# A change to a kernel

A Trainium2 kernel in raw Bass. Each change is traced through the code before it is run; then its result is given, and at the end why.

## The inputs

From the reference program:

~~~python
kernel_name = 'mk_adaln_d1_jaxref_r8_479349'
_drawn_inputs = setup_inputs
def setup_inputs(seed: int=0):
    np.random.seed(seed)
    _w = jnp.asarray
    def _L0_attn_setup():
        import jax, jax.numpy as jnp
        import numpy as np
        B, S, H = (4, 256, 256)
        key = jax.random.key(seed)
        k1, k2, k3 = jax.random.split(key, 3)
        xav_qkv = float(np.sqrt(6.0 / (H + 3 * H)))
        xav_out = float(np.sqrt(6.0 / (H + H)))
        return {'hidden_states': jax.random.normal(k1, (B, S, H), dtype=jnp.float32), 'w_qkv': jax.random.uniform(k2, (3 * H, H), minval=-xav_qkv, maxval=xav_qkv, dtype=jnp.float32), 'b_qkv': jnp.zeros((3 * H,), dtype=jnp.float32), 'w_out': jax.random.uniform(k3, (H, H), minval=-xav_out, maxval=xav_out, dtype=jnp.float32), 'b_out': jnp.zeros((H,), dtype=jnp.float32)}
    _L0_attn_in = _L0_attn_setup()
    def _L0_ffn_setup():
        import jax, jax.numpy as jnp
        import numpy as np
        GROUP_SIZE = 64
        def ternary_quant(w_fp32, g=GROUP_SIZE):
            w = w_fp32.astype(jnp.bfloat16)
            w_g = w.reshape(-1, g)
            scale = jnp.clip(jnp.mean(jnp.abs(w_g), axis=-1, keepdims=True), 1e-08, None)
            q = jnp.clip(jnp.round(w_g / scale), -1, 1)
            w_hat = (q * scale).reshape(w.shape)
            return w + jax.lax.stop_gradient(w_hat - w)
        def rms_norm(x):
            eps = jnp.finfo(x.dtype).eps.astype(jnp.float32)
            xf = x.astype(jnp.float32)
            inv = jax.lax.rsqrt(jnp.mean(xf * xf, axis=-1, keepdims=True) + eps)
            return (xf * inv).astype(x.dtype)
        key = jax.random.key(seed)
        k1, k2, k3 = jax.random.split(key, 3)
        B, S, D = (2, 256, 256)
        H = 4 * D
        x = jax.random.normal(k1, (B, S, D), dtype=jnp.float32).astype(jnp.bfloat16)
        w_gate_up = jax.random.normal(k2, (2 * H, D), dtype=jnp.float32) * 0.02
        w_proj = jax.random.normal(k3, (D, H), dtype=jnp.float32) * 0.02
        return {'x': x, 'w_gate_up': w_gate_up, 'w_proj': w_proj}
    _L0_ffn_in = _L0_ffn_setup()
    _L0_c = _w((lambda *s: np.random.randn(*s).astype(np.float32) * 0.05)(2, 256))
    _L0_wmod = _w((lambda *s: np.random.randn(*s).astype(np.float32) * 0.05)(256, 6 * 256) * 256 ** (-0.5))
    _d = {'L0_attn_hidden_states': _L0_attn_in['hidden_states'], 'L0_attn_w_qkv': _L0_attn_in['w_qkv'], 'L0_attn_b_qkv': _L0_attn_in['b_qkv'], 'L0_attn_w_out': _L0_attn_in['w_out'], 'L0_attn_b_out': _L0_attn_in['b_out'], 'L0_ffn_w_gate_up': _L0_ffn_in['w_gate_up'], 'L0_ffn_w_proj': _L0_ffn_in['w_proj'], 'L0_c': _L0_c, 'L0_wmod': _L0_wmod}
    _x0 = _d['L0_attn_hidden_states']
    _d['L0_attn_hidden_states'] = jax.random.normal(jax.random.fold_in(jax.random.key(seed), 1), (2, 512, 256), dtype=_x0.dtype)
    del _x0
    return _d
def setup_inputs(seed=0):
    import zlib
    import numpy as np
    out = dict(_drawn_inputs(seed))
    spreads = {'L0_attn_b_qkv': (0.0, 0.333), 'L0_attn_b_out': (0.0, 0.338)}
    factors = {}
    for name, (base, spread) in spreads.items():
        noise = np.random.default_rng([zlib.crc32(name.encode()), seed]).standard_normal(out[name].shape)
        drawn = base * np.exp(spread * noise) if base else spread * noise
        out[name] = jnp.asarray(drawn.astype(out[name].dtype))
    for name, factor in factors.items():
        out[name] = (out[name] * factor).astype(out[name].dtype)
    return out
~~~

## The kernel

This version passes the check below. Parts that the changes do not touch are left out, as marked.

~~~python
import concourse.bass as bass
from concourse import mybir
from contextlib import ExitStack
F32 = mybir.dt.float32
F32R = mybir.dt.float32r
BF16 = mybir.dt.bfloat16
FP16 = mybir.dt.float16
ALU = mybir.AluOpType
ACT = mybir.ActivationFunctionType
AX = mybir.AxisListType
P = 128
B, S, D = 2, 512, 256
HID = 4 * D
TB = S // P
NT = B * TB
DC = D // P
HT = HID // P
GROUP = 64
CH = 1024
NG = CH // GROUP
GU_CHUNKS = 2 * HID * D // (P * CH)
PR_CHUNKS = D * HID // (P * CH)
NCH = GU_CHUNKS + PR_CHUNKS
CT = HT // PR_CHUNKS
STAGE = 4
WARM = [7, 3]
SCALE = 1.0 / 16.0
LN_EPS = 1e-5
RMS_EPS = 2.0 ** -23
MIN_SCALE = 1.0011717677116394e-08
MAGIC = 1.5 * 2.0 ** 23
SPLIT = 1.0 + 2.0 ** -9
SA, CA, GA, SB, CB, GB = range(6)
RATIO_STEPS = 6
# ... lines 35 to 61 stand in the diff
        _ORDER += [("z2T", 1, 0, 4), ("z2T", 1, 1, 5)]
    if _u in W_T_AFTER_HIDDEN:
# ... lines 64 to 66 left out
for _n in range(NT):
# ... lines 68 to 77 left out
def build(nc, x_d, wqkv_d, bqkv_d, wout_d, bout_d, wgu_d, wpr_d, c_d, wmod_d, out_d):
    ctx = ExitStack()
    with ctx:
        attention = ExitStack()
        def sb(name, shape, dt=F32, scope=ctx):
            return scope.enter_context(nc.sbuf_tensor(name, shape, dt))
        def sem(name):
            return ctx.enter_context(nc.semaphore(name))
# ... lines 86 to 96 left out
        modc = sb("modc", [P, 6, DC, B])
        gabs = sb("gabs", [P, DC, B])
        gsgn = sb("gsgn", [P, DC, B])
        cbo = sb("cbo", [P, DC])
# ... lines 101 to 103 left out
        gaB = sb("gaB_sb", [P, B, D])
        gcbB = sb("gcbB_sb", [P, B, D])
# ... lines 106 to 111 stand in the diff
        mv = sb("mv", [P, NT, 2])
        stats2 = sb("stats2", [P, NT, 6])
        mv2 = sb("mv2", [P, NT, 2])
# ... lines 115 to 119 left out
        rowmax = sb("rowmax", [P, NT])
        smax = sb("smax", [P, NT])
        nbias = sb("nbias", [P, NT])
        rsum = sb("rsum", [P, NT])
        rinv = sb("rinv", [P, NT])
# ... lines 125 to 127 left out
        wq = sb("wq", [P, NCH, CH], BF16)
        gsum = sb("gsum", [P, NCH, NG])
        gscale = sb("gscale", [P, NCH, NG], BF16)
        ginv = sb("ginv", [P, NCH, NG])
        quant = sb("quant", [P, 2, CH], FP16)
# ... lines 133 to 152 stand in the diff
        sg = sb("sg", [P, 2, S])
        g32 = sb("g32", [P, 2, S])
# ... lines 155 to 160 left out
        d_x = [sem(f"d_x{k}") for k in range(2 * B)]
        d_wqk, d_wv, d_wout = sem("d_wqk"), sem("d_wv"), sem("d_wout")
        d_modA, d_modG, d_modB = sem("d_modA"), sem("d_modG"), sem("d_modB")
        d_w = [sem(f"d_w{k}") for k in range(NCH)]
# ... lines 165 to 167 left out
        s_dve = sem("s_dve")
# ... lines 169 to 176 left out
        s_cbo = sem("s_cbo")
        s_res = sem("s_res")
# ... lines 179 to 203 stand in the diff
        s_tern = sem("s_tern")
        s_wT = sem("s_wT")
# ... lines 206 to 214 left out
        def written(eng, *use):
            k, n = USES[use]
            eng.wait_ge(bank_written[k], n + 1)
            return bank[k]
        def reader_done(name, *at):
            if name in ("S", "PT", "PV", "V", "gate", "up", "Y", "ms"):
# ... lines 221 to 227 stand in the diff
                    "woT": (s_woT, 1), "vecs": (s_vecs, 1), "M": (s_M, 1), "cbo": (s_cbo, 1),
                    "gaB": (s_B, 1), "gcbB": (s_B, 2), "gbB": (s_B, 3)}[name]
# ... lines 230 to 233 left out
        def _(sp):
# ... lines 235 to 238 left out
            def load_x(b):
                for half in range(2):
                    i = TB // 2 * half
                    sp.dma_start(x[:, b * TB + i:b * TB + i + 2, :].rearrange("p i d -> p (i d)"),
                                 x_v[b, :, i * D:(i + 2) * D]).then_inc(d_x[2 * b + half], 16)
# ... lines 244 to 250 left out
            sp.dma_start(wmod[:, :, 2 * D:3 * D], wmod_v[:, :, 2 * D:3 * D]).then_inc(d_modG, 16)
# ... lines 252 to 270 left out
        def _(pool):
# ... lines 272 to 280 left out
            def link(ins):
                chain[0] += 1
                ins.then_inc(s_pool, 1)
                pool.wait_ge(s_pool, chain[0])
# ... lines 285 to 290 left out
            def add_bias(n):
                pool.wait_ge(s_B, 2)
                pool.wait_ge(s_z, n + 1)
                pool.tensor_tensor(x[:, n, :], x[:, n, :], gcbB[:, n // TB, :], ALU.add).then_inc(s_xb, 1)
            def rstd2_of(n):
                pool.wait_ge(s_mv2, n + 1)
# ... lines 297 to 303 left out
            def straight_through(k, step):
                w, t = wq[:, QORDER[k], :], what[:, k % 2, :]
                if step == 0:
                    pool.wait_ge(s_what, k + 1)
                    pool.tensor_tensor(t, t, w, ALU.subtract).then_inc(s_tern, 1)
# ... lines 309 to 332 stand in the diff
                ins = pool.tensor_tensor(acc[:, b, :], acc[:, b, :], sq[:, u % 2, :], ALU.add)
                ins.then_inc(s_acc, 1)
# ... lines 335 to 337 left out
            rms_of(1)
        @block.scalar
# ... lines 340 to 358 stand in the diff
                ins.then_inc(s_B, 1)
            def exponentials(n):
                ps = written(act, "S", n)
                act.wait_ge(s_nb, n + 1)
                if n >= 2:
                    written(act, "PT", n - 2)
                ins = act.activation(prob[:, n % 2, :], ps[:, :], ACT.Exp, bias=nbias[:, n:n + 1],
                                     scale=SCALE, accum_out=rsum[:, n:n + 1])
                ins.then_inc(s_prob, 1)
            def prob_t(n):
# ... lines 369 to 390 stand in the diff
                    dst = wguT[:, c, :, :, :].rearrange("p d t h -> p (d t h)")
                    ins = act.activation(dst, ps, ACT.Copy)
                else:
                    oc = c - GU_CHUNKS
                    ins = act.activation(wprT[:, :, oc * P:(oc + 1) * P],
# ... lines 396 to 435 stand in the diff
                    act.wait_ge(s_g, u - 1)
                ins = act.activation(sg[:, u % 2, :], ps[:, :], ACT.Silu)
                ins.then_inc(s_sg, 1)
            def halves(u):
                c, b, t = HIDDEN[u]
                act.wait_ge(s_g, u + 1)
                act.activation(ghi[:, b, c * CT + t, :], g32[:, u % 2, :], ACT.Copy).then_inc(s_ghi, 1)
                if c * CT + t == 0:
                    dst = acc[:, b, :]
                else:
                    dst = sq[:, u % 2, :]
                    if u >= 3:
                        act.wait_ge(s_acc, added(u - 2))
                act.activation(dst, g32[:, u % 2, :], ACT.Square).then_inc(s_sq, 1)
            silu(0)
            for u in range(1, len(HIDDEN) + 1):
                if u - 2 in W_T_AFTER_HIDDEN:
                    w_t(QORDER[len(W_T_AFTER) + W_T_AFTER_HIDDEN.index(u - 2)])
# ... lines 454 to 469 stand in the diff
                    if i % 2 == 0:
# ... lines 471 to 476 left out
            def normalise(b):
                dve.wait_ge(s_rstd, b + 1)
                for n in range(b * TB, b * TB + TB):
                    dve.tensor_scalar(z[:, n, :], x[:, n, :], mv[:, n, 0:1], rstd[:, n:n + 1],
                                      ALU.subtract, ALU.mult).then_inc(s_z, 1)
# ... lines 482 to 494 left out
            def values(n):
                ps = written(dve, "V", n)
# ... lines 497 to 557 stand in the diff
                                      ps[:, 0:(last - first) * DC * B])
                ins.then_inc(s_mod, 1)
                dve.wait_ge(s_mod, part + 1)
                if ready is not None:
# ... lines 562 to 572 stand in the diff
            dve.wait_ge(s_ec, 1)
            link(dve.tensor_scalar(e1[:, :, :], ec[:, :, :], 1.0, None, ALU.add))
            link(dve.reciprocal(rc[:, :, :], e1[:, :, :]))
# ... lines 576 to 599 stand in the diff
            for oc in range(DC):
# ... lines 601 to 635 stand in the diff
                dve.wait_ge(s_sg, u + 1)
# ... lines 637 to 642 left out
            def rest(u):
                c, b, t = HIDDEN[u]
                dve.wait_ge(s_ghi, u + 1)
                dve.tensor_tensor(glo[:, b, c * CT + t, :], g32[:, u % 2, :],
                                  ghi[:, b, c * CT + t, :].bitcast(F32), ALU.subtract).then_inc(s_glo, 1)
            def mean_squares(b):
                ps = written(dve, "ms", b)
                dve.tensor_scalar(msq[:, b * TB:b * TB + TB], ps[:, 0:TB], 1.0 / HID, RMS_EPS,
                                  ALU.mult, ALU.add).then_inc(s_msq, 1)
            product(0)
            for u in range(1, len(HIDDEN) + 1):
# ... lines 654 to 661 stand in the diff
                b = n // TB
                ps = written(dve, "Y", n)
                if n % TB == 0:
                    dve.wait_ge(s_rms, b + 1)
                dve.scalar_tensor_tensor(y[:, n % 2, :], ps[:, 0:D], rms[:, n:n + 1], gbB[:, b, :],
                                         ALU.mult, ALU.mult).then_inc(s_y, 1)
# ... lines 668 to 670 left out
                dve.tensor_tensor(x[:, n, :], x[:, n, :], y[:, n % 2, :], ALU.add).then_inc(s_out, 1)
        @block.tensor
        def _(pe):
            def take(*use):
                k, n = USES[use]
                if n:
                    pe.wait_ge(*reader_done(*BEFORE[use]))
                return bank[k]
            def done(ins, *use):
                ins.then_inc(bank_written[USES[use][0]], 1)
            def z_t(name, b, dc, ready):
                ps = take(name, b, dc)
                for i in range(TB):
                    pe.wait_ge(ready, b * TB + i + 1)
# ... lines 685 to 687 left out
            def modulation(name, first, last):
                ps = take(name)
                for s in range((last - first) * DC):
                    col = first * D + s * P
                    for k in range(2):
# ... lines 693 to 712 stand in the diff
                ins = pe.matmul(ps[:, :], ones[:, :], src[:, :, :].rearrange("p s q -> p (s q)"),
                                start=True, stop=True)
                done(ins, name)
# ... lines 716 to 726 stand in the diff
                for k in range(TB):
                    ins = pe.transpose(ps[:, k * P:(k + 1) * P], prob[:, n % 2, k * P:(k + 1) * P], ident[:, :])
                done(ins, "PT", n)
# ... lines 730 to 741 stand in the diff
                for j in range(CH // P):
                    if c < GU_CHUNKS:
                        dc, t = j // CT, j % CT
                        src = wq[:, c, t * D + dc * P:t * D + (dc + 1) * P]
                    else:
                        half, t = j // CT, j % CT
                        src = wq[:, c, half * P * CT + t:(half + 1) * P * CT:CT]
                    ins = pe.transpose(ps[:, j * P:(j + 1) * P], src, identb[:, :])
                done(ins, "wT", c)
# ... lines 751 to 790 left out
                                       ident[:, :])
# ... lines 792 to 811 stand in the diff
                    ins = pe.matmul(ps[:, oc:oc + 1], woT[:, j, oc * P:(oc + 1) * P], cols[:, 0, j, 4:5],
# ... lines 813 to 815 left out
            pe.wait_ge(s_M, 1)
            pe.wait_ge(s_vecs, 1)
# ... lines 818 to 828 left out
            for n in range(TB, NT):
# ... lines 830 to 851 stand in the diff
            last_of = [max(u for u, h in enumerate(HIDDEN) if h[1] == b) for b in range(B)]
            def squares(b):
# ... lines 854 to 859 left out
            for u, (c, b, t) in enumerate(HIDDEN):
                if t == 0:
# ... lines 862 to 868 stand in the diff
                    z_t("z2T", 1, 0, s_z2)
# ... lines 870 to 874 left out
            pe.wait_ge(s_wT, NCH)
# ... lines 876 to 890 left out
def kernel(**inputs):
# ... lines 892 to 897 left out
    for name in _INS:
        a = _np.ascontiguousarray(inputs[name])
        arrays[f"in_{name}"] = a
        args.append(nc.dram_tensor(f"in_{name}", a.shape, _mybir.dt.from_np(a.dtype), kind="ExternalInput").ap())
# ... lines 902 to 905 left out
~~~

## The check

Each version is built for the chip and then run in the instruction-level simulator with its race detector on. The run must end, and the outputs must be finite and agree with the reference within bounds. A version can fail by a data race, a semaphore race, a deadlock, NaN or inf, wrong values, a read of memory that it has not written, or a refusal by the build. The simulator fills memory that was never written with NaN and refuses most reads of bytes that still belong to an earlier tile.

## Change 1, to the kernel above

~~~diff
--- before.py
+++ after.py
@@ -35,27 +35,33 @@
 QORDER = [0, 2, 1, 3, 4, 5]
 BLOCKS = [(0, 0), (1, 0), (0, 1), (1, 1)]
 HIDDEN = [(c, b, t) for c, b in BLOCKS for t in range(CT)]
-W_T_AFTER = [2, 3, 4, 6]
+W_T_AFTER = [2, 3, 4, 7]
+GB_AT = 1
+Z2T_AFTER = 6
+QUANT_AT = {0: [(3, 0), (3, 1)], 1: [(3, 2), (3, 3)], 2: [(3, 4), (3, 5), (3, 6)], 3: [(4, 0)],
+            4: [(4, 1), (4, 2)], 5: [(4, 3)], 6: [(4, 4), (4, 5)], 7: [(4, 6)], 8: []}
 W_T_AFTER_HIDDEN = [4, 13]
 MS0_AFTER = 9
 _ORDER = [
     ("cols", 6), ("A", 0), ("vecs", 1), ("modA", 6), ("woT", 7), ("zT", 0, 0, 4), ("zT", 0, 1, 5),
-    ("modG", 6), ("T", 0, 0, 2), ("T", 0, 1, 3), ("M", 0), ("cbo", 6), ("gaB", 4), ("V", 0, 6), ("V", 1, 7),
+    ("M", 0), ("modG", 6), ("T", 0, 0, 2), ("T", 0, 1, 3), ("cbo", 6), ("gaB", 4), ("V", 0, 6), ("V", 1, 7),
     ("S", 0, 0), ("S", 1, 1), ("V", 2, 6), ("V", 3, 7), ("zT", 1, 0, 4), ("zT", 1, 1, 5),
     ("T", 1, 0, 2), ("T", 1, 1, 3), ("gcbB", 4), ("V", 4, 6), ("V", 5, 7), ("V", 6, 6), ("V", 7, 7),
     ("modB", 5),
 ]
-for _n in range(NT):
-    _ORDER.append(("PT", _n, 2 + _n % 2))
-    if _n + 2 < NT:
-        _ORDER.append(("S", _n + 2, _n % 2))
-    _ORDER.append(("PV", _n, 6 + _n % 2))
-    if _n == 1:
+for _m in range(NT + 1):
+    if _m < NT:
+        _ORDER.append(("PT", _m, 2 + _m % 2))
+    if _m + 2 < NT:
+        _ORDER.append(("S", _m + 2, _m % 2))
+    if _m >= 1:
+        _ORDER.append(("PV", _m - 1, 7 - _m % 2))
+    if _m == GB_AT:
         _ORDER.append(("gbB", 5))
-    if _n == 5:
+    if _m in W_T_AFTER:
+        _ORDER.append(("wT", QORDER[W_T_AFTER.index(_m)], 4 + _m % 2))
+    if _m == Z2T_AFTER:
         _ORDER += [("z2T", 0, 0, 4), ("z2T", 0, 1, 5)]
-    if _n in W_T_AFTER:
-        _ORDER.append(("wT", QORDER[W_T_AFTER.index(_n)], 4 + _n % 2))
 for _u in range(len(HIDDEN)):
     _ORDER += [("gate", _u, _u % 2), ("up", _u, 2 + _u % 2)]
     if _u == 2:
@@ -106,6 +112,9 @@
         gbB = sb("gbB_sb", [P, B, D])
         uk = sb("uk", [P, DC])
         bqr = sb("bqr", [P, 2, P])
+        h32 = sb("h32", [P, DC, S])
+        hhi = sb("hhi", [P, DC, B, S], F32R)
+        hlo = sb("hlo", [P, DC, B, S], F32R)
         bqbk = sb("bqbk", [P, 1])
         cqs = sb("cqs", [P, NT])
         stats = sb("stats", [P, NT, 6])
@@ -133,20 +142,21 @@
         what = sb("what", [P, 2, CH], BF16)
         wguT = sb("wguT", [P, GU_CHUNKS, DC, CT, P], F32R)
         wprT = sb("wprT", [P, HT, D], F32R)
-        h2 = sb("h2", [P, DC, S])
-        h2hi = sb("h2hi", [P, DC, B, S], F32R)
-        h2lo = sb("h2lo", [P, DC, B, S], F32R)
         wqkv = sb("wqkv", [P, 3, 2, D], scope=attention)
         wout = sb("wout", [P, DC, D], scope=attention)
         wmod = sb("wmod", [P, 2, 6 * D], scope=attention)
         woT = sb("woT_sb", [P, 2, D], scope=attention)
-        A = sb("A_sb", [P, DC, D], scope=attention)
-        M = sb("M_sb", [P, DC, D + 2], scope=attention)
-        hT = sb("hT", [P, DC, B, S], scope=attention)
-        TT = sb("TT", [P, DC, B, S], scope=attention)
-        V = sb("V_sb", [P, NT, D], scope=attention)
+        Ahi = sb("Ahi", [P, DC, D], F32R, attention)
+        Alo = sb("Alo", [P, DC, D], F32R, attention)
+        Mhi = sb("Mhi", [P, DC, D + 2], F32R, attention)
+        Mlo = sb("Mlo", [P, DC, D + 2], F32R, attention)
+        Thi = sb("Thi", [P, DC, B, S], F32R, attention)
+        Tlo = sb("Tlo", [P, DC, B, S], F32R, attention)
+        Vhi = sb("Vhi", [P, NT, D], F32R, attention)
+        Vlo = sb("Vlo", [P, NT, D], F32R, attention)
         prob = sb("prob", [P, 2, S], scope=attention)
-        probT = sb("probT", [P, 2, TB, P], scope=attention)
+        PThi = sb("PThi", [P, 2, TB * P], F32R, attention)
+        PTlo = sb("PTlo", [P, 2, TB * P], F32R, attention)
         attention.close()
         ghi = sb("ghi", [P, B, HT, S], F32R)
         glo = sb("glo", [P, B, HT, S], F32R)
@@ -179,25 +189,31 @@
         s_y = sem("s_y")
         s_modA = sem("s_modA")
         s_modB = sem("s_modB")
+        s_Ahi = sem("s_Ahi")
         s_A = sem("s_A")
         s_woT = sem("s_woT")
+        s_Mhi = sem("s_Mhi")
         s_M = sem("s_M")
+        s_mcol = sem("s_mcol")
         s_vecs = sem("s_vecs")
         s_diag = sem("s_diag")
         s_B = sem("s_B")
-        s_hT = sem("s_hT")
+        s_h = sem("s_h")
+        s_hi = sem("s_hi")
+        s_lo = sem("s_lo")
+        s_Thi = sem("s_Thi")
         s_T = sem("s_T")
         s_V = sem("s_V")
+        s_Vhi = sem("s_Vhi")
+        s_Vlo = sem("s_Vlo")
         s_xb = sem("s_xb")
         s_nb = sem("s_nb")
         s_prob = sem("s_prob")
+        s_PThi = sem("s_PThi")
         s_probT = sem("s_probT")
         s_mv2 = sem("s_mv2")
         s_rstd2 = sem("s_rstd2")
         s_z2 = sem("s_z2")
-        s_h2 = sem("s_h2")
-        s_hi = sem("s_hi")
-        s_lo = sem("s_lo")
         s_cast = sem("s_cast")
         s_ratio = sem("s_ratio")
         s_what = sem("s_what")
@@ -221,7 +237,7 @@
                 return {"S": s_prob, "PT": s_probT, "PV": s_res, "V": s_V, "gate": s_sg, "up": s_g,
                         "Y": s_y, "ms": s_msq}[name], at[0] + 1
             if name in ("zT", "T", "z2T"):
-                return {"zT": s_hT, "T": s_T, "z2T": s_h2}[name], DC * at[0] + at[1] + 1
+                return s_T if name == "T" else s_h, DC * (at[0] + (B if name == "z2T" else 0)) + at[1] + 1
             if name == "wT":
                 return s_wT, QORDER.index(at[0]) + 1
             return {"cols": (s_cols, 1), "modA": (s_mod, 1), "modG": (s_mod, 2), "modB": (s_mod, 3), "A": (s_A, 1),
@@ -309,24 +325,34 @@
                 else:
                     pool.wait_ge(s_tern, 2 * k + 1)
                     pool.tensor_tensor(w, w, t, ALU.add).then_inc(s_tern, 1)
+            def values_lo(n):
+                pool.wait_ge(s_V, n + 1)
+                pool.wait_ge(s_Vhi, n + 1)
+                pool.tensor_tensor(Vlo[:, n, :], z[:, n, :], Vhi[:, n, :].bitcast(F32),
+                                   ALU.subtract).then_inc(s_Vlo, 1)
             rstd_of(0)
             rstd_of(1)
-            add_bias(0)
+            for n in range(TB):
+                values_lo(n)
             straight_through(0, 0)
             straight_through(0, 1)
+            add_bias(0)
             add_bias(1)
+            for n in range(TB, NT):
+                values_lo(n)
             straight_through(1, 0)
             straight_through(1, 1)
             for n in range(NT):
                 if n + 2 < NT:
                     add_bias(n + 2)
                 rstd2_of(n)
-                if n in (0, 2, 4):
-                    straight_through(2 + n // 2, 0)
-                    straight_through(2 + n // 2, 1)
+                if n in (0, 2, 5):
+                    k = {0: 2, 2: 3, 5: 4}[n]
+                    straight_through(k, 0)
+                    straight_through(k, 1)
             for u, (c, b, t) in enumerate(HIDDEN):
-                if u in (5, 9):
-                    straight_through(5, u // 9)
+                if u in (8, 11):
+                    straight_through(5, u // 11)
                 if c * CT + t == 0:
                     continue
                 pool.wait_ge(s_sq, u + 1)
@@ -340,19 +366,25 @@
         def _(act):
             act.wait_ge(s_cols, 1)
             act.activation(ec[:, :, :], cols[:, 0, :, 0:2], ACT.Exp, scale=-1.0).then_inc(s_ec, 1)
-            def h_chunk(b, dc):
-                ps = written(act, "zT", b, dc)
+            def input_chunk(name, b, dc, shift):
+                use = DC * (b + (B if name == "z2T" else 0)) + dc
+                ps = written(act, name, b, dc)
                 if b == 0 and dc == 0:
-                    act.wait_ge(s_modA, 1)
-                ins = act.activation(hT[:, dc, b, :], ps[:, :], ACT.Identity, bias=modc[:, SA, dc, b:b + 1],
-                                     scale=modc[:, CA, dc, b:b + 1])
-                ins.then_inc(s_hT, 1)
-            def t_chunk(b, dc):
+                    act.wait_ge(s_modA if name == "zT" else s_modB, 1)
+                if use >= DC:
+                    act.wait_ge(s_lo, use - DC + 1)
+                act.activation(h32[:, dc, :], ps[:, :], ACT.Identity, bias=modc[:, shift, dc, b:b + 1],
+                               scale=modc[:, shift + 1, dc, b:b + 1]).then_inc(s_h, 1)
+                act.wait_ge(s_h, use + 1)
+                act.activation(hhi[:, dc, b, :], h32[:, dc, :], ACT.Copy).then_inc(s_hi, 1)
+            def t_hi(b, dc):
                 ps = written(act, "T", b, dc)
                 if b == 0 and dc == 0:
                     act.wait_ge(s_vecs, 1)
-                ins = act.activation(TT[:, dc, b, :], ps[:, :], ACT.Identity, bias=uk[:, dc:dc + 1])
-                ins.then_inc(s_T, 1)
+                act.activation(Thi[:, dc, b, :], ps[:, :], ACT.Identity, bias=uk[:, dc:dc + 1]).then_inc(s_Thi, 1)
+            def v_hi(n):
+                act.wait_ge(s_V, n + 1)
+                act.activation(Vhi[:, n, :], z[:, n, :], ACT.Copy).then_inc(s_Vhi, 1)
             def spread(name, dst):
                 ps = written(act, name)
                 ins = act.activation(dst[:, :, :].rearrange("p b d -> p (b d)"), ps[:, :], ACT.Copy)
@@ -369,22 +401,11 @@
                 ps = written(act, "PT", n)
                 if n >= 2:
                     written(act, "PV", n - 2)
-                ins = act.activation(probT[:, n % 2, :, :].rearrange("p k q -> p (k q)"), ps[:, :], ACT.Copy)
-                ins.then_inc(s_probT, 1)
+                    act.wait_ge(s_probT, n - 1)
+                act.activation(PThi[:, n % 2, :], ps[:, :], ACT.Copy).then_inc(s_PThi, 1)
             def cast(k):
                 act.wait_ge(d_w[k], 16)
                 act.activation(wq[:, QORDER[k], :], raw[:, k % STAGE, :], ACT.Copy).then_inc(s_cast, 1)
-            def h2_chunk(b, dc):
-                ps = written(act, "z2T", b, dc)
-                if b == 0 and dc == 0:
-                    act.wait_ge(s_modB, 1)
-                if b == 1:
-                    act.wait_ge(s_lo, dc + 1)
-                ins = act.activation(h2[:, dc, :], ps[:, :], ACT.Identity, bias=modc[:, SB, dc, b:b + 1],
-                                     scale=modc[:, CB, dc, b:b + 1])
-                ins.then_inc(s_h2, 1)
-                act.wait_ge(s_h2, DC * b + dc + 1)
-                act.activation(h2hi[:, dc, b, :], h2[:, dc, :], ACT.Copy).then_inc(s_hi, 1)
             def w_t(c):
                 ps = written(act, "wT", c)[:, :].bitcast(BF16)
                 if c < GU_CHUNKS:
@@ -396,40 +417,47 @@
                                          ps.rearrange("p (h o) -> p h o", h=HT), ACT.Copy)
                 ins.then_inc(s_wT, 1)
             ps = written(act, "A")
-            act.activation(A[:, :, :].rearrange("p c e -> p (c e)"), ps[:, :], ACT.Copy).then_inc(s_A, 1)
+            act.activation(Ahi[:, :, :].rearrange("p c e -> p (c e)"), ps[:, :], ACT.Copy).then_inc(s_Ahi, 1)
             ps = written(act, "woT")
             act.activation(woT[:, :, :].rearrange("p j o -> p (j o)"), ps[:, :], ACT.Copy).then_inc(s_woT, 1)
-            h_chunk(0, 0)
-            h_chunk(0, 1)
+            input_chunk("zT", 0, 0, SA)
+            input_chunk("zT", 0, 1, SA)
             cast(0)
+            ps = written(act, "M")
+            act.activation(Mhi[:, :, 0:D], ps[:, :].rearrange("p (c o) -> p c o", c=DC), ACT.Copy).then_inc(s_Mhi, 1)
+            t_hi(0, 0)
             cast(1)
-            t_chunk(0, 0)
-            t_chunk(0, 1)
-            ps = written(act, "M")
-            act.activation(M[:, :, 0:D], ps[:, :].rearrange("p (c o) -> p c o", c=DC), ACT.Copy).then_inc(s_M, 1)
+            t_hi(0, 1)
             spread("gaB", gaB)
-            h_chunk(1, 0)
-            h_chunk(1, 1)
+            v_hi(0)
+            v_hi(1)
+            cast(2)
             exponentials(0)
-            t_chunk(1, 0)
-            t_chunk(1, 1)
+            v_hi(2)
+            v_hi(3)
+            input_chunk("zT", 1, 0, SA)
+            input_chunk("zT", 1, 1, SA)
+            exponentials(1)
+            t_hi(1, 0)
+            t_hi(1, 1)
             spread("gcbB", gcbB)
-            exponentials(1)
-            cast(2)
+            for n in range(TB, NT):
+                v_hi(n)
             cast(3)
-            for n in range(NT):
-                prob_t(n)
-                if n + 2 < NT:
-                    exponentials(n + 2)
-                if n + 4 < NCH:
-                    cast(n + 4)
-                if n == 2:
+            for m in range(NT + 1):
+                if m < NT:
+                    prob_t(m)
+                if m + 2 < NT:
+                    exponentials(m + 2)
+                if m + 4 < NCH:
+                    cast(m + 4)
+                if m - 1 == GB_AT:
                     spread("gbB", gbB)
-                if n - 1 in W_T_AFTER:
-                    w_t(QORDER[W_T_AFTER.index(n - 1)])
-                if n == 6:
-                    h2_chunk(0, 0)
-                    h2_chunk(0, 1)
+                if m - 1 in W_T_AFTER:
+                    w_t(QORDER[W_T_AFTER.index(m - 1)])
+                if m - 1 == Z2T_AFTER:
+                    input_chunk("z2T", 0, 0, SB)
+                    input_chunk("z2T", 0, 1, SB)
             def silu(u):
                 ps = written(act, "gate", u)
                 if u >= 2:
@@ -454,16 +482,18 @@
                 if u < len(HIDDEN):
                     silu(u)
                 if u == 3:
-                    h2_chunk(1, 0)
-                    h2_chunk(1, 1)
+                    input_chunk("z2T", 1, 0, SB)
+                    input_chunk("z2T", 1, 1, SB)
                 halves(u - 1)
         @block.vector
         def _(dve):
             chain = [0]
-            def link(ins):
+            def mark(ins):
                 chain[0] += 1
                 ins.then_inc(s_dve, 1)
-                dve.wait_ge(s_dve, chain[0])
+                return chain[0]
+            def link(ins):
+                dve.wait_ge(s_dve, mark(ins))
             def stats_of(b):
                 for i in range(TB):
                     n = b * TB + i
@@ -497,61 +527,80 @@
                 if n == 0:
                     dve.wait_ge(s_B, 1)
                 dve.tensor_scalar(cqs[:, n:n + 1], ps[:, D:D + 1], bqbk[:, 0:1], SCALE, ALU.add, ALU.mult)
-                ins = dve.tensor_tensor(V[:, n, :], ps[:, 0:D], gaB[:, n // TB, :], ALU.mult)
-                ins.then_inc(s_V, 1)
-            def maximum(n):
+                dve.tensor_tensor(z[:, n, :], ps[:, 0:D], gaB[:, n // TB, :], ALU.mult).then_inc(s_V, 1)
+            def row_maximum(n):
                 ps = written(dve, "S", n)
-                link(dve.reduce_max(rowmax[:, n:n + 1], ps[:, :], AX.X))
-                link(dve.tensor_scalar(smax[:, n:n + 1], rowmax[:, n:n + 1], SCALE, cqs[:, n:n + 1],
-                                       ALU.mult, ALU.add))
+                return mark(dve.reduce_max(rowmax[:, n:n + 1], ps[:, :], AX.X))
+            def maximum(n, ready):
+                dve.wait_ge(s_dve, ready)
+                return mark(dve.tensor_scalar(smax[:, n:n + 1], rowmax[:, n:n + 1], SCALE, cqs[:, n:n + 1],
+                                              ALU.mult, ALU.add))
+            def bias(n, ready):
+                dve.wait_ge(s_dve, ready)
                 dve.tensor_scalar(nbias[:, n:n + 1], smax[:, n:n + 1], -1.0, cqs[:, n:n + 1],
                                   ALU.mult, ALU.add).then_inc(s_nb, 1)
-            def residual(n):
+            def prob_lo(n):
+                ps = written(dve, "PT", n)
+                dve.wait_ge(s_PThi, n + 1)
+                if n >= 2:
+                    written(dve, "PV", n - 2)
+                dve.tensor_tensor(PTlo[:, n % 2, :], ps[:, :], PThi[:, n % 2, :].bitcast(F32),
+                                  ALU.subtract).then_inc(s_probT, 1)
+            def t_lo(b, dc):
+                ps = written(dve, "T", b, dc)
+                dve.wait_ge(s_Thi, DC * b + dc + 1)
+                dve.scalar_tensor_tensor(Tlo[:, dc, b, :], ps[:, :], uk[:, dc:dc + 1],
+                                         Thi[:, dc, b, :].bitcast(F32), ALU.add, ALU.subtract).then_inc(s_T, 1)
+            def input_lo(use, dc):
+                dve.wait_ge(s_hi, DC * use + dc + 1)
+                dve.tensor_tensor(hlo[:, dc, use % B, :], h32[:, dc, :], hhi[:, dc, use % B, :].bitcast(F32),
+                                  ALU.subtract).then_inc(s_lo, 1)
+            def inverse_sum(n):
                 dve.wait_ge(s_prob, n + 1)
-                link(dve.reciprocal(rinv[:, n:n + 1], rsum[:, n:n + 1]))
+                return mark(dve.reciprocal(rinv[:, n:n + 1], rsum[:, n:n + 1]))
+            def residual(n, ready):
+                dve.wait_ge(s_dve, ready)
                 ps = written(dve, "PV", n)
                 dve.wait_ge(s_xb, n + 1)
-                ins = dve.scalar_tensor_tensor(x[:, n, :], ps[:, 0:D], rinv[:, n:n + 1], x[:, n, :],
-                                               ALU.mult, ALU.add)
-                ins.then_inc(s_res, 1)
-                dve.wait_ge(s_res, n + 1)
-                link(dve.bn_stats(stats2[:, n, :], x[:, n, :]))
-                dve.bn_aggr(mv2[:, n, :], stats2[:, n, :]).then_inc(s_mv2, 1)
+                dve.scalar_tensor_tensor(x[:, n, :], ps[:, 0:D], rinv[:, n:n + 1], x[:, n, :],
+                                         ALU.mult, ALU.add).then_inc(s_res, 1)
             def normalise2(n):
                 dve.wait_ge(s_rstd2, n + 1)
+                dve.wait_ge(s_Vlo, n + 1)
                 dve.tensor_scalar(z[:, n, :], x[:, n, :], mv2[:, n, 0:1], rstd2[:, n:n + 1],
                                   ALU.subtract, ALU.mult).then_inc(s_z2, 1)
             def each_of(v, c):
                 return v[:, c, :].unsqueeze(2).to_broadcast([P, NG, GROUP])
             def groups(v):
                 return v.rearrange("p (g n) -> p g n", n=GROUP)
-            def means(k):
-                c, done_steps = QORDER[k], RATIO_STEPS * k
-                dve.wait_ge(s_cast, k + 1)
-                dve.tensor_reduce(gsum[:, c, :], groups(wq[:, c, :]), AX.X, ALU.add,
-                                  apply_absolute_value=True).then_inc(s_ratio, 1)
-                dve.wait_ge(s_ratio, done_steps + 1)
-                dve.tensor_scalar(gscale[:, c, :], gsum[:, c, :], 1.0 / GROUP, MIN_SCALE, ALU.mult, ALU.max)\
-                   .then_inc(s_ratio, 1)
-                dve.wait_ge(s_ratio, done_steps + 2)
-                dve.reciprocal(ginv[:, c, :], gscale[:, c, :]).then_inc(s_ratio, 1)
-            def rounded(k):
-                c, q, done_steps = QORDER[k], quant[:, k % 2, :], RATIO_STEPS * k
-                dve.wait_ge(s_ratio, done_steps + 3)
-                if k >= 2:
+            def quantise(k, step):
+                c, q = QORDER[k], quant[:, k % 2, :]
+                if step == 0:
+                    dve.wait_ge(s_cast, k + 1)
+                else:
+                    dve.wait_ge(s_ratio, RATIO_STEPS * k + step)
+                if step == 3 and k >= 2:
                     dve.wait_ge(s_what, k - 1)
-                dve.scalar_tensor_tensor(groups(q), groups(wq[:, c, :]), 1.0 / SPLIT, each_of(ginv, c),
-                                         ALU.mult, ALU.mult).then_inc(s_ratio, 1)
-                dve.wait_ge(s_ratio, done_steps + 4)
-                dve.tensor_scalar(q, q, MAGIC, MAGIC, ALU.add, ALU.subtract).then_inc(s_ratio, 1)
-                dve.wait_ge(s_ratio, done_steps + 5)
-                dve.tensor_scalar(q, q, 1.0, -1.0, ALU.min, ALU.max).then_inc(s_ratio, 1)
-            def scaled(k):
-                dve.wait_ge(s_ratio, RATIO_STEPS * (k + 1))
-                if k >= 2:
-                    dve.wait_ge(s_tern, 2 * (k - 1))
-                dve.tensor_tensor(groups(what[:, k % 2, :]), groups(quant[:, k % 2, :]),
-                                  each_of(gscale, QORDER[k]), ALU.mult).then_inc(s_what, 1)
+                if step == 0:
+                    ins = dve.tensor_reduce(gsum[:, c, :], groups(wq[:, c, :]), AX.X, ALU.add,
+                                            apply_absolute_value=True)
+                elif step == 1:
+                    ins = dve.tensor_scalar(gscale[:, c, :], gsum[:, c, :], 1.0 / GROUP, MIN_SCALE,
+                                            ALU.mult, ALU.max)
+                elif step == 2:
+                    ins = dve.reciprocal(ginv[:, c, :], gscale[:, c, :])
+                elif step == 3:
+                    ins = dve.scalar_tensor_tensor(groups(q), groups(wq[:, c, :]), 1.0 / SPLIT,
+                                                   each_of(ginv, c), ALU.mult, ALU.mult)
+                elif step == 4:
+                    ins = dve.tensor_scalar(q, q, MAGIC, MAGIC, ALU.add, ALU.subtract)
+                elif step == 5:
+                    ins = dve.tensor_scalar(q, q, 1.0, -1.0, ALU.min, ALU.max)
+                else:
+                    if k >= 2:
+                        dve.wait_ge(s_tern, 2 * (k - 1))
+                    ins = dve.tensor_tensor(groups(what[:, k % 2, :]), groups(q), each_of(gscale, c), ALU.mult)
+                ins.then_inc(s_ratio if step < RATIO_STEPS else s_what, 1)
             def modulation(part, first, last, ready=None):
                 ps = written(dve, ("modA", "modG", "modB")[part])
                 ins = dve.tensor_copy(modc[:, first:last, :, :].rearrange("p j c b -> p (j c b)"),
@@ -562,11 +611,6 @@
                     slot = first + 1
                     dve.tensor_scalar(modc[:, slot, :, :], modc[:, slot, :, :], 1.0, None, ALU.add)\
                        .then_inc(ready, 1)
-            def lower(b):
-                for dc in range(DC):
-                    dve.wait_ge(s_hi, DC * b + dc + 1)
-                    dve.tensor_tensor(h2lo[:, dc, b, :], h2[:, dc, :], h2hi[:, dc, b, :].bitcast(F32),
-                                      ALU.subtract).then_inc(s_lo, 1)
             ps = written(dve, "cols")
             ins = dve.tensor_copy(cols[:, :, :, :].rearrange("p a k r -> p (a k r)"), ps[:, 0:24])
             ins.then_inc(s_cols, 1)
@@ -576,24 +620,46 @@
             dve.tensor_tensor(sc[:, :, :], cols[:, 0, :, 0:2], rc[:, :, :], ALU.mult).then_inc(s_sc, 1)
             dve.tensor_copy(bqr[:, :, :], cols[:, 0, :, 2:3].to_broadcast([P, 2, P])).then_inc(s_bqr, 1)
             stats_of(0)
+            ps = written(dve, "A")
+            dve.wait_ge(s_Ahi, 1)
+            dve.tensor_tensor(Alo[:, :, :].rearrange("p c e -> p (c e)"), ps[:, :],
+                              Ahi[:, :, :].rearrange("p c e -> p (c e)").bitcast(F32),
+                              ALU.subtract).then_inc(s_A, 1)
             ps = written(dve, "vecs")
+            wqbk = ps[:, 2:4].unsqueeze(2).to_broadcast([P, DC, 2])
+            dve.tensor_copy(Mhi[:, :, D:D + 2], wqbk).then_inc(s_mcol, 1)
             dve.tensor_copy(uk[:, :], ps[:, 0:2])
-            dve.tensor_copy(M[:, :, D:D + 1].rearrange("p c o -> p (c o)"), ps[:, 2:4])
-            dve.tensor_copy(bqbk[:, :], ps[:, 4:5]).then_inc(s_vecs, 1)
+            dve.tensor_copy(bqbk[:, :], ps[:, 4:5])
+            dve.wait_ge(s_mcol, 1)
+            dve.tensor_tensor(Mlo[:, :, D:D + 2], wqbk, Mhi[:, :, D:D + 2].bitcast(F32),
+                              ALU.subtract).then_inc(s_vecs, 1)
             modulation(0, SA, CA + 1, s_modA)
             normalise(0)
+            input_lo(0, 0)
             stats_of(1)
+            input_lo(0, 1)
+            ps = written(dve, "M")
+            dve.wait_ge(s_Mhi, 1)
+            dve.tensor_tensor(Mlo[:, :, 0:D], ps[:, :].rearrange("p (c o) -> p c o", c=DC),
+                              Mhi[:, :, 0:D].bitcast(F32), ALU.subtract).then_inc(s_M, 1)
             modulation(1, GA, GA + 1)
             gate(GA)
             diagonals(diag, modc[:, GA, :, :])
-            normalise(1)
-            means(0)
+            t_lo(0, 0)
+            quantise(0, 0)
+            t_lo(0, 1)
             ps = written(dve, "cbo")
             dve.tensor_tensor(cbo[:, :], ps[:, 0:DC], cols[:, 1, :, 5], ALU.add).then_inc(s_cbo, 1)
+            normalise(1)
             values(0)
             values(1)
-            maximum(0)
-            maximum(1)
+            quantise(0, 1)
+            for n in range(2):
+                top = row_maximum(n)
+                quantise(0, 2 + n)
+                top = maximum(n, top)
+                quantise(0, 4 + n)
+                bias(n, top)
             values(2)
             values(3)
             dve.wait_ge(s_cbo, 1)
@@ -601,35 +667,56 @@
                 last = dve.tensor_scalar(gcb[:, oc, :], modc[:, GA, oc, :], cbo[:, oc:oc + 1], None, ALU.mult)
             link(last)
             diagonals(diag2, gcb[:, :, :])
-            rounded(0)
-            scaled(0)
-            means(1)
-            values(4)
-            values(5)
-            rounded(1)
-            scaled(1)
-            values(6)
-            values(7)
+            quantise(0, 6)
+            input_lo(1, 0)
+            input_lo(1, 1)
+            for step in range(4):
+                quantise(1, step)
+            t_lo(1, 0)
+            quantise(1, 4)
+            t_lo(1, 1)
+            quantise(1, 5)
+            quantise(1, 6)
+            for n in range(TB, NT):
+                values(n)
+            quantise(2, 0)
             modulation(2, SB, GB + 1, s_modB)
             gate(GB)
             dve.wait_ge(s_B, 1)
             diagonals(diag, modc[:, GB, :, :])
-            means(2)
-            rounded(2)
-            for n in range(NT):
-                if n + 2 < NT:
-                    maximum(n + 2)
-                if n in (0, 2, 4, 7):
-                    scaled({0: 2, 2: 3, 4: 4, 7: 5}[n])
-                residual(n)
-                if n >= 1:
-                    normalise2(n - 1)
-                if n in (0, 2, 5):
-                    means({0: 3, 2: 4, 5: 5}[n])
-                if n in (1, 3, 6):
-                    rounded({1: 3, 3: 4, 6: 5}[n])
-                if n == 6:
-                    lower(0)
+            for step in range(1, RATIO_STEPS + 1):
+                quantise(2, step)
+            for m in range(NT + 1):
+                pieces = QUANT_AT[m]
+                if m < NT:
+                    prob_lo(m)
+                if m + 2 < NT:
+                    top = row_maximum(m + 2)
+                if m >= 1:
+                    inverse = inverse_sum(m - 1)
+                if m + 2 < NT:
+                    top = maximum(m + 2, top)
+                if m >= 2:
+                    normalise2(m - 2)
+                if m + 2 < NT:
+                    bias(m + 2, top)
+                if m - 1 == Z2T_AFTER:
+                    input_lo(2, 0)
+                    input_lo(2, 1)
+                if m >= 1:
+                    residual(m - 1, inverse)
+                for k, step in pieces[0:1]:
+                    quantise(k, step)
+                if m >= 1:
+                    dve.wait_ge(s_res, m)
+                    squares = mark(dve.bn_stats(stats2[:, m - 1, :], x[:, m - 1, :]))
+                for k, step in pieces[1:2]:
+                    quantise(k, step)
+                if m >= 1:
+                    dve.wait_ge(s_dve, squares)
+                    dve.bn_aggr(mv2[:, m - 1, :], stats2[:, m - 1, :]).then_inc(s_mv2, 1)
+                for k, step in pieces[2:]:
+                    quantise(k, step)
             normalise2(NT - 1)
             def product(u):
                 ps = written(dve, "up", u)
@@ -654,8 +741,11 @@
                 if u < len(HIDDEN):
                     product(u)
                 if u == 4:
-                    lower(1)
+                    input_lo(3, 0)
+                    input_lo(3, 1)
                 rest(u - 1)
+                if 1 <= u <= RATIO_STEPS + 1:
+                    quantise(5, u - 1)
                 if u == MS0_AFTER + 1:
                     mean_squares(0)
             for n in range(NT):
@@ -693,20 +783,28 @@
                         ins = pe.matmul(ps[:, s * B:s * B + B], wmod[:, k, col:col + P], sc[:, k, :],
                                         start=(k == 0), stop=(k == 1))
                 done(ins, name)
+            def split_product(out, halves, steps, upper=None, lower=None):
+                if upper:
+                    pe.wait_ge(*upper)
+                for h, g in ((0, 0), (0, 1), (1, 0)):
+                    if h + g == 1 and h == 0 and lower:
+                        pe.wait_ge(*lower)
+                    for k in range(steps):
+                        a, b = halves(k)
+                        ins = pe.matmul(out, a[h], b[g], start=(k == h == g == 0), stop=(h == 1 and k == steps - 1))
+                return ins
             def q_keys(b, ec_):
                 ps = take("T", b, ec_)
-                for dc in range(DC):
-                    pe.wait_ge(s_hT, DC * b + dc + 1)
-                    ins = pe.matmul(ps[:, :], A[:, dc, ec_ * P:(ec_ + 1) * P], hT[:, dc, b, :],
-                                    start=(dc == 0), stop=(dc == DC - 1))
-                done(ins, "T", b, ec_)
+                done(split_product(
+                    ps[:, :], lambda dc: ([a[:, dc, ec_ * P:(ec_ + 1) * P] for a in (Ahi, Alo)],
+                                          [h[:, dc, b, :] for h in (hhi, hlo)]),
+                    DC, (s_hi, DC * (b + 1)), (s_lo, DC * (b + 1))), "T", b, ec_)
             def values(n):
                 b, i = n // TB, n % TB
                 ps = take("V", n)
-                for dc in range(DC):
-                    ins = pe.matmul(ps[:, 0:D + 1], hT[:, dc, b, i * P:(i + 1) * P], M[:, dc, 0:D + 1],
-                                    start=(dc == 0), stop=(dc == DC - 1))
-                done(ins, "V", n)
+                done(split_product(
+                    ps[:, 0:D + 2], lambda dc: ([h[:, dc, b, i * P:(i + 1) * P] for h in (hhi, hlo)],
+                                                [m[:, dc, :] for m in (Mhi, Mlo)]), DC), "V", n)
             def spread(name, src, k):
                 ps = take(name)
                 pe.wait_ge(s_diag, k)
@@ -716,11 +814,10 @@
             def scores(n):
                 b, i = n // TB, n % TB
                 ps = take("S", n)
-                pe.wait_ge(s_T, DC * (b + 1))
-                for dc in range(DC):
-                    ins = pe.matmul(ps[:, :], TT[:, dc, b, i * P:(i + 1) * P], hT[:, dc, b, :],
-                                    start=(dc == 0), stop=(dc == DC - 1))
-                done(ins, "S", n)
+                done(split_product(
+                    ps[:, :], lambda dc: ([t[:, dc, b, i * P:(i + 1) * P] for t in (Thi, Tlo)],
+                                          [h[:, dc, b, :] for h in (hhi, hlo)]),
+                    DC, (s_Thi, DC * (b + 1)), (s_T, DC * (b + 1))), "S", n)
             def prob_t(n):
                 ps = take("PT", n)
                 pe.wait_ge(s_prob, n + 1)
@@ -730,12 +827,12 @@
             def context(n):
                 b = n // TB
                 ps = take("PV", n)
-                pe.wait_ge(s_probT, n + 1)
-                pe.wait_ge(s_V, TB * (b + 1))
-                for k in range(TB):
-                    ins = pe.matmul(ps[:, 0:D], probT[:, n % 2, k, :], V[:, b * TB + k, :],
-                                    start=(k == 0), stop=(k == TB - 1))
-                done(ins, "PV", n)
+                pe.wait_ge(s_Vhi, TB * (b + 1))
+                pe.wait_ge(s_Vlo, TB * (b + 1))
+                done(split_product(
+                    ps[:, 0:D], lambda k: ([p[:, n % 2, k * P:(k + 1) * P] for p in (PThi, PTlo)],
+                                           [v[:, b * TB + k, :] for v in (Vhi, Vlo)]),
+                    TB, (s_PThi, n + 1), (s_probT, n + 1)), "PV", n)
             def w_t(c):
                 ps = take("wT", c)[:, :].bitcast(BF16)
                 pe.wait_ge(s_tern, 2 * (QORDER.index(c) + 1))
@@ -792,20 +889,19 @@
             done(ins, "woT")
             z_t("zT", 0, 0, s_z)
             z_t("zT", 0, 1, s_z)
-            pe.wait_ge(d_modG, 16)
-            modulation("modG", GA, GA + 1)
-            pe.wait_ge(s_A, 1)
-            pe.wait_ge(s_hT, DC)
-            q_keys(0, 0)
-            q_keys(0, 1)
+            ps = take("M")
             pe.wait_ge(s_woT, 1)
-            ps = take("M")
             pe.wait_ge(d_wv, 16)
             for dc in range(DC):
                 for j in range(2):
                     ins = pe.matmul(ps[:, dc * D:(dc + 1) * D], wqkv[:, 2, j, dc * P:(dc + 1) * P],
                                     woT[:, j, :], start=(j == 0), stop=(j == 1))
             done(ins, "M")
+            pe.wait_ge(d_modG, 16)
+            modulation("modG", GA, GA + 1)
+            pe.wait_ge(s_A, 1)
+            q_keys(0, 0)
+            q_keys(0, 1)
             ps = take("cbo")
             for oc in range(DC):
                 for j in range(2):
@@ -830,22 +926,24 @@
                 values(n)
             pe.wait_ge(d_modB, 16)
             modulation("modB", SB, GB + 1)
-            for n in range(NT):
-                prob_t(n)
-                if n + 2 < NT:
-                    scores(n + 2)
-                context(n)
-                if n == 1:
+            for m in range(NT + 1):
+                if m < NT:
+                    prob_t(m)
+                if m + 2 < NT:
+                    scores(m + 2)
+                if m >= 1:
+                    context(m - 1)
+                if m == GB_AT:
                     spread("gbB", diag, 3)
-                if n == 5:
+                if m in W_T_AFTER:
+                    w_t(QORDER[W_T_AFTER.index(m)])
+                if m == Z2T_AFTER:
                     z_t("z2T", 0, 0, s_z2)
                     z_t("z2T", 0, 1, s_z2)
-                if n in W_T_AFTER:
-                    w_t(QORDER[W_T_AFTER.index(n)])
             def hidden(name, u, c, b, t):
                 ps = take(name, u)
                 for dc in range(DC):
-                    for h, half in enumerate((h2hi, h2lo)):
+                    for h, half in enumerate((hhi, hlo)):
                         ins = pe.matmul(ps[:, :], wguT[:, c, dc, t, :], half[:, dc, b, :],
                                         start=(dc == 0 and h == 0), stop=(dc == DC - 1 and h == 1))
                 done(ins, name, u)
@@ -862,7 +960,7 @@
                     if b == 0:
                         pe.wait_ge(s_wT, 2 * c + 2)
                     if c == 0:
-                        pe.wait_ge(s_lo, DC * (b + 1))
+                        pe.wait_ge(s_lo, DC * (B + b + 1))
                 hidden("gate", u, c, b, t)
                 hidden("up", u, c + PR_CHUNKS, b, t)
                 if u == 2:
~~~

### Trace

1. Hunks, in order.
- Schedule: `W_T_AFTER` [2, 3, 4, 7], new `GB_AT`, `Z2T_AFTER`, `QUANT_AT`; M moves before modG on bank 0; the attention order runs m = 0..8 with PV one trip late.
- SBUF: `h2`, `h2hi`, `h2lo` become `h32`, `hhi`, `hlo`; A, M, hT, TT, V, probT become F32R hi/lo pairs.
- Semaphores: `s_Ahi`, `s_Mhi`, `s_mcol`, `s_h`, `s_Thi`, `s_Vhi`, `s_Vlo`, `s_PThi` are new; `s_hT` and `s_h2` go. `reader_done` is renumbered.
- Pool: `values_lo`, reordered `straight_through` and `add_bias`.
- ACT: `input_chunk`, `t_hi`, `v_hi`, loop over m.
- DVE: residual halves, V product into `z`, quantisation in seven steps.
- PE: `split_product` for T, V, S and PV; `hidden` reads `hhi`, `hlo`.

2. Space. Removed attention buffers: 2048 + 2064 + 3·8192 + 4096 = 32784 bytes. Added pairs: 4096 + 4128 + 16384 + 16384 + 8192 = 49184. The h buffers keep 20480. The attention scope is then 6144 + 2048 + 12288 + 2048 + 49184 + 4096 = 75808 bytes, and the later `ghi`, `glo`, `sg`, `g32` already take 73728 over the same bytes. Growth is small against the roughly 208 KiB that the Trainium skill's SBUF page gives; the visible large permanent buffers (x, z, raw, wq, quant, what, wguT, wprT, h) add about 96 KiB. It fits.

3. Does the overlay hit live data? Summing the sizes alone puts Thi at 30752, Tlo 38944, Vhi 47136, Vlo 55328, prob 63520, PThi 67616, PTlo 71712. `sg` covers 65536–69632, `g32` 69632–73728. `silu(0)` waits for gate 0 to be written. PE issues that gate after `context(7)`, which waits `(s_PThi, 8), (s_probT, 8)`; the Trainium skill's TensorE page says matmuls complete in program order. `s_probT` 8 also covers DVE's read of PThi. Vlo was written by Pool and PE waited `s_Vlo` 8. Closed.

4. h buffers. `input_chunk` numbers uses 0..3 for zT and 4..7 for z2T. Use 2 waits `s_lo` ≥ 1, so h32[0] has been read by `input_lo(0, 0)`, which itself waited `s_hi` 1; use 7 waits 6. The ACT read-after-write is fenced by `act.wait_ge(s_h, use + 1)`. `input_lo(2, 0)` waits `s_hi` ≥ 5 and writes index 2 % 2 = 0. Could z2T overwrite `hhi` still needed by scores? scores(7) is issued at m = 5, and z2T(0) at m = 6 on the same PE, so `written(act, "z2T", ...)` closes it. The hidden wait DC·(B + b + 1) gives 6 and 8, matching.

5. A and M. DVE reads bank 0 for Alo after `s_Ahi`, so ACT and DVE do not meet in the bank, and `take("M")` waits `s_A`. Mlo likewise follows `s_Mhi`; S(0) then waits `s_M`. Columns D and D+1 of Mhi are written by DVE under `s_mcol`, and Mlo's under `s_vecs`; PE waits both `s_M` and `s_vecs` before V, so all 258 columns are written. Each subtraction has one PSUM input. `uk` and `bqbk` carry no increment of their own. `uk` reaches `t_lo` through `s_vecs`, ACT's wait and `s_Thi`; `bqbk` reaches values(0) through `s_B` ≥ 1, since the gaB spread follows `t_hi`. Both copies precede the incrementing Mlo instruction on the FIFO engine.

6. `split_product`. `k == h == g == 0` is true only for the first matmul, and stop falls on (1, 0) with the last k. One group per bank keeps the accumulate bits right. In (0, 1) the second operand's low half is read, and the lower wait precedes it. q_keys waits `s_hi` and `s_lo` at 2 or 4; scores waits `s_Thi`, `s_T`. V has no own h wait, but V(0..3) follow q_keys(0, ·) on PE and V(4..7) follow T(1, ·) per `_ORDER`. The dropped lo·lo term is second order in the rounding.

7. V through `z`. values(n) writes z[n] after V(n) is written, and zT transposes of that row precede it on PE. `v_hi` waits `s_V`; `values_lo` waits both; `normalise2` waits `s_Vlo` n + 1 before rewriting z[n]. Is every reader covered? ACT's read precedes `s_Vhi`, which Pool awaited. Closed.

8. First-part deadlock check. DVE `t_lo(0, 1)` needs ACT `t_hi(0, 1)`, after cast(1) only. `input_lo(0, 1)` needs z_t and modA, both earlier. Pool's `values_lo(0..3)` needs v_hi(3), which needs DVE values(3), after bias(1); S(0), S(1) do not need V(2). ACT exponentials(1) waits `s_nb` 2, already before values(2) on DVE. `quantise(2, 6)` waits `s_tern` 2, from Pool's `straight_through(0, ·)`, before any add_bias. Closed.

9. Main loop. m = 0: PT0 takes bank 2 after `s_T` 3; ACT writes PThi, DVE PTlo, then `s_probT` 1. m = 1: context(0) uses bank 6 after `s_V` 7; `_ORDER` gives 7 − 1 = 6. m = 2: PT2 needs `s_probT` 1; ACT waits PV0 written and `s_probT` ≥ 1 before reusing PThi slot 0, and DVE waits PV0 before PTlo. Banks 4/5: gbB at m = 1 on 5, wT at 2 (4), 3 (5), 4 (4), z2T at 6, wT at 7 on 5 after `s_h` 6. ACT serves z2T at its m = 7 and the wT at m = 8, which the NT + 1 loop reaches.

10. z2T(0) at m = 6 needs `s_z2` 4: `normalise2(3)` runs at DVE m = 5 and needs mv2 4 from m = 4. Last trip: residual(7) at m = 8, then `normalise2(NT - 1)`. DVE chains use `s_dve` values from `mark`: maximum waits its own reduce, bias its own maximum, residual its reciprocal, bn_aggr `squares`. cqs is written ahead of the awaited reduce in every case.

11. Quantisation. Steps 0..5 give six `s_ratio` increments per k and step 6 gives `s_what`; `QUANT_AT` lists (3, 0)..(3, 6), (4, 0)..(4, 6) once each. Does Pool block DVE? At n = 5 Pool waits `s_what` 5, from (4, 6) at DVE m = 7. Before it DVE needs `s_xb` 7 (add_bias(6), n = 4) and `s_rstd2` 6, both issued ahead of that wait. (5, 0..6) run at u = 1..7; Pool waits for `s_what` 6 at u = 8, and finishes at 11, before wT after u = 13. wT after u = 4 needs `s_tern` 10, done at n = 5. At u = 4, `s_wT` ≥ 4 is met by the wT at m = 7.

12. The hidden-phase order and some load waits are left out; nothing printed depends on them differently. No fault was found. The riskiest new access is normalise2's rewrite of `z`, closed by `dve.wait_ge(s_Vlo, n + 1)`. Next is the `hhi` reuse, closed by PE order and the z2T bank wait. The forecast is a pass.

Verdict before the run: it passes the check (chance of passing: 84 in 100).

### Result

The version deadlocked.

~~~text
DeadlockException: Deadlock detected!
simulate(): machine quiescent with 33 timeline(s) still parked — deadlock:
  core 0 I-109: parked on SemWait { wait: SyncWait { sync_type: semaphore, id: 156, ant_name: Some("s_V"), wait_mode: sem_ge_imm, wait_value: Some(3), wait_reg: None }, receive_overhead_ns: 8 }
  core 0 I-1283: parked on SemWait { wait: SyncWait { sync_type: semaphore, id: 152, ant_name: Some("s_hi"), wait_mode: sem_ge_imm, wait_value: Some(4), wait_reg: None }, receive_overhead_ns: 29 }
  core 0 I-290: parked on SemWait { wait: SyncWait { sync_type: semaphore, id: 160, ant_name: Some("s_nb"), wait_mode: sem_ge_imm, wait_value: Some(1), wait_reg: None }, receive_overhead_ns: 8 }
[cut]
~~~

## Trying a fix

The message is cut. Of its printed lines, `s_nb` wait 1 fits ACT's `exponentials(0)`, `s_V` wait 3 fits Pool's `values_lo(2)`, and `s_hi` wait 4 fits PE's `q_keys(1, 0)`. All three lead back to DVE, which must issue `bias(0)` before `values(2)`. In the new `for n in range(2)` loop, `quantise(0, 2 + n)` and `quantise(0, 4 + n)` make the order 2, 4, 3, 5. Steps 0, 1 and 2 bring `s_ratio` to 3. Step 4 waits for 4, whose increment belongs to step 3, queued behind it on DVE. So `bias(0)` is never reached, ACT never gets to `input_chunk("zT", 1, 0, SA)`, and `s_hi` stays at 2. A repair has to issue steps 2 to 5 in ascending order. Weakening the `s_ratio` wait would round unwritten ratios. The other calls ascend, `QUANT_AT` included.

~~~diff
--- before.py
+++ after.py
@@ -657,7 +657,7 @@
             for n in range(2):
                 top = row_maximum(n)
-                quantise(0, 2 + n)
+                quantise(0, 2 + 2 * n)
                 top = maximum(n, top)
-                quantise(0, 4 + n)
+                quantise(0, 3 + 2 * n)
                 bias(n, top)
             values(2)
~~~

The loop now issues steps 2 and 3 at n = 0 and 4 and 5 at n = 1. Each waits for a count that the step before it supplies, and `s_ratio` reaches 6 before `quantise(0, 6)`. `bias(0)` and `bias(1)` then release both exponentials. No buffer or semaphore is added. The remaining risk is a fault in the main loop or the numerics, which the early stop hid; recounting the later quantisation waits shows no cycle. Chance of passing: 85 in 100.

The patched version passed the check.

The run confirms that steps 2, 3, 4, 5 in ascending order clear the deadlock and that nothing it hid fails the check; the patched version was not run on a chip. The patch cures the fault. It adds no wait, gives up no part of the change, and keeps quantisation steps between the parts of the row maximum. The two changed lines were tested together only. Ordinary calls before or after the loop would mend it as well.

## Why change 1 failed

The rule comes from the code: on one in-order engine, a wait that only increments queued behind it on that engine could meet is never met. Before the change, `means`, `rounded` and `scaled` fixed the order of a chunk's steps in straight lines. `quantise(k, step)` leaves that order to its callers. The Trainium skill's TensorE page calls the VectorE queue strict FIFO and its page on hangs lists unsatisfiable semaphore waits as a cause, so a chip would hang too (not run).

The trace in hindsight. Step 8 went wrong. It listed the bias, exponential and `s_tern` waits around this loop and wrote "Closed." without unrolling `quantise(0, 2 + n)` and `quantise(0, 4 + n)`. Its remark that ACT's `s_nb` 2 comes "already before values(2) on DVE" assumed that the DVE gets through the loop.

Step 11 counted "six `s_ratio` increments per k" and checked that `QUANT_AT` lists each step of chunks 3 and 4 once. It tested neither the issue order for chunk 0 nor each threshold against the increments already issued. Unrolling the two trips would have shown it.

Step 12's "No fault was found" therefore fell. The buffer sums in steps 2 and 3 recount correctly, and the patched version passed with the rest of the change in place.

To carry over. When a chain of steps guarded by one counting semaphore is interleaved into a loop on one engine, write out the issued step numbers trip by trip and compare each wait with the increments issued before it; a correct total does not show a correct order.
